# A change to a kernel

A Trainium2 kernel in raw Bass for eight cores. Each change is traced through the code before it is run; then its result is given, and at the end why.

## The inputs

From the reference program:

~~~python
kernel_name = 'mk_seq_postln_d1_jaxref_4096_555321'
def setup_inputs(seed: int = 0):
    np.random.seed(seed)
    _w = jnp.asarray
    def _L0_attn_setup():
        import jax, jax.numpy as jnp
        import numpy as np
        BLOCK_H = 32
        BLOCK_W = 32
        N_FEAT = 4096
        K_FEAT = 4096
        key = jax.random.key(seed)
        k1, k2, k3 = jax.random.split(key, 3)
        data = jax.random.normal(k1, (4, 1024, K_FEAT), dtype=jnp.float32)
        weight = jax.random.normal(k2, (N_FEAT, K_FEAT), dtype=jnp.float32) * 0.02
        nb, kb = (N_FEAT // BLOCK_H, K_FEAT // BLOCK_W)
        block_pattern = jax.random.randint(k3, (nb, kb), 0, 2, dtype=jnp.int32)
        mask = jnp.repeat(jnp.repeat(block_pattern, BLOCK_H, axis=0), BLOCK_W, axis=1)
        return {'data': data, 'weight': weight, 'mask': mask}
    _L0_attn_in = _L0_attn_setup()
    def _L0_ffn_setup():
        import jax, jax.numpy as jnp
        import numpy as np
        OUT, IN = (4096, 4096)
        PACKED = (OUT * IN + 1) // 2
        def _dequant_weight(weight_packed, scale, zero_point):
            low = (weight_packed & 15).astype(jnp.float32)
            high = (weight_packed >> 4 & 15).astype(jnp.float32)
            unpacked = jnp.stack([low, high], axis=1).reshape(-1)
            w = unpacked[:OUT * IN].reshape(OUT, IN)
            return (w - zero_point) * scale
        key = jax.random.key(seed)
        k1, k2, k3, k4, k5 = jax.random.split(key, 5)
        x = jax.random.normal(k1, (4, 2048, IN), dtype=jnp.float32)
        weight_packed = jax.random.randint(k2, (PACKED,), 0, 256, dtype=jnp.int32)
        scale = jax.random.uniform(k3, (OUT, 1), dtype=jnp.float32) * 0.01 + 0.0001
        zero_point = jax.random.uniform(k4, (OUT, 1), dtype=jnp.float32) * 8.0
        bias = jax.random.normal(k5, (OUT,), dtype=jnp.float32) * 0.02
        return {'x': x, 'weight_packed': weight_packed, 'scale': scale, 'zero_point': zero_point, 'bias': bias}
    _L0_ffn_in = _L0_ffn_setup()
    _d = {
        "L0_attn_data": _L0_attn_in["data"],
        "L0_attn_weight": _L0_attn_in["weight"],
        "L0_attn_mask": _L0_attn_in["mask"],
        "L0_ffn_weight_packed": _L0_ffn_in["weight_packed"],
        "L0_ffn_scale": _L0_ffn_in["scale"],
        "L0_ffn_zero_point": _L0_ffn_in["zero_point"],
        "L0_ffn_bias": _L0_ffn_in["bias"],
    }
    _x0 = _d["L0_attn_data"]
    _d["L0_attn_data"] = jax.random.normal(jax.random.fold_in(jax.random.key(seed), 1), (2, 4096, 4096), dtype=_x0.dtype)
    del _x0
    return _d
~~~

## The kernel

This version passes the check below. Parts that the changes do not touch are left out, as marked.

~~~python
import numpy as np
from contextlib import ExitStack
import concourse.bass as bass
import concourse.mybir as mybir
from concourse.bass_utils import run_bass_kernel_spmd
F32 = mybir.dt.float32
BF16 = mybir.dt.bfloat16
I32 = mybir.dt.int32
AF = mybir.ActivationFunctionType
ALU = mybir.AluOpType
AX = mybir.AxisListType
N_CORES = 8
KAPPA = 0.5 ** 0.5
def build_program(D, SC):
    assert D == 4096 and SC == 1024
    C = 32
    HW = 512
    NV0 = 1
    NCG = 8
    NCH = 8
    nc = bass.Bass("TRN2", target_bir_lowering=False,
                   dynamic_dma_scratch_size=1024)
    t_xk = nc.dram_tensor("xk", [NCG, 128, 4 * SC], F32, kind="ExternalInput")
    t_w0 = nc.dram_tensor("w0", [NCG, 128, 512 * NV0], F32, kind="ExternalInput")
    t_w1 = nc.dram_tensor("w1", [C - NV0, 2, 128, 2048], F32, kind="ExternalInput")
    t_mk = nc.dram_tensor("mk", [C, 2, 128, 2048], I32, kind="ExternalInput")
    t_pk = nc.dram_tensor("pk", [NCH, 8, 64, 2048], I32, kind="ExternalInput")
    t_szb = nc.dram_tensor("szb", [NCH, 3 * HW], F32, kind="ExternalInput")
    t_sh = nc.dram_tensor("sh", [128, 1], I32, kind="ExternalInput")
    t_out = nc.dram_tensor("out", [SC, D], F32, kind="ExternalOutput")
    with ExitStack() as st_:
        E = st_.enter_context
        xbuf = E(nc.sbuf_tensor("xbuf", [128, 2 * C * HW], BF16))
        hbuf = E(nc.sbuf_tensor("hbuf", [128, 2 * C * HW], BF16))
        ring = E(nc.sbuf_tensor("ring", [128, 20480], F32))
        acc = E(nc.sbuf_tensor("acc", [128, 3072], F32))
        ones = E(nc.sbuf_tensor("ones", [128, 128], F32))
        invd = E(nc.sbuf_tensor("invd", [128, 1], F32))
        one1 = E(nc.sbuf_tensor("one1", [128, 1], F32))
        epsk = E(nc.sbuf_tensor("epsk", [128, 1], F32))
        bmr = E(nc.sbuf_tensor("bmr", [128, 2 * 2 * C], F32))
        bm = E(nc.sbuf_tensor("bm", [128, 4 * C], F32))
        shs = E(nc.sbuf_tensor("shs", [128, 1], I32))
        epsc = E(nc.sbuf_tensor("epsc", [128, 1], F32))
        mv1 = E(nc.sbuf_tensor("mv1", [128, 16], F32))
        nv1 = E(nc.sbuf_tensor("nv1", [128, 8], F32))
        rr1 = E(nc.sbuf_tensor("rr1", [128, 8], F32))
        esum = E(nc.sbuf_tensor("esum", [128, 8], F32))
        st2 = E(nc.sbuf_tensor("st2", [128, 128], F32))
        red2 = E(nc.sbuf_tensor("red2", [128, 16], F32))
        mv2 = E(nc.sbuf_tensor("mv2", [128, 16], F32))
        nv2 = E(nc.sbuf_tensor("nv2", [128, 8], F32))
        rr2 = E(nc.sbuf_tensor("rr2", [128, 8], F32))
        nm2 = E(nc.sbuf_tensor("nm2", [128, 8], F32))
# ... lines 55 to 60 left out
        ps = [E(nc.psum_tensor("ps%d" % i, [128, HW], F32)) for i in range(8)]
        RB_WM, RB_WR, RB_MR = 0, 32768, 57344
        def f32_at(byte, n):
            return ring[:, byte // 4: byte // 4 + n]
        def i32_at(byte, n):
            return ring_i[:, byte // 4: byte // 4 + n]
        def bf_at(byte, n):
            return ring_bf[:, byte // 2: byte // 2 + n]
        def wm_w(v, c):
            o = 4096 * (v % 4) + 128 * c
            return ring_bf[:, o: o + 128]
        def xt(h, c):
            o = C * HW * h + HW * c
            return xbuf[:, o: o + HW]
        def ht(h, v):
            o = C * HW * h + HW * v
            return hbuf[:, o: o + HW]
        def slab(v):
            return bf_at(RB_WR + 1024 * v, HW) if v < 24 else bf_at(1024 * (v - 24), HW)
        def slab4(k):
            return bf_at(RB_WR + 4096 * k, 4 * HW) if k < 6 else bf_at(4096 * (k - 6), 4 * HW)
        def hct(j, n):
            o = 2 * D * (j // 2) + 2 * HW * n + j % 2
            return bass.AP(xbuf, o, [[2 * C * HW, 128], [2, HW]])
        def x2_cols(j, c0, cn):
            o = 2 * D * (j // 2) + 2 * c0 + j % 2
            return bass.AP(xbuf, o, [[2 * C * HW, 128], [2, cn]])
        def h_tok(h, v, j):
            o = C * HW * h + HW * v + 256 * (j // 2) + j % 2
            return bass.AP(hbuf, o, [[2 * C * HW, 128], [2, 128]])
        def acc_tok(o, j):
            return bass.AP(acc, o + 256 * (j // 2) + j % 2, [[3072, 128], [2, 128]])
        def stg_at(k):
            return 24576 // 4 + 1024 * (k % 2)
        def tmp(t):
            return f32_at(8192 + 2048 * t, HW)
        def fout(j, half):
            b = 16384 if j % 2 == 0 else RB_MR
            return f32_at(b + 8192 * half, 2048)
        def bcrow(n, r):
            o = 1536 * (n % 2) + HW * r
            return acc[:, o: o + HW]
        def acc_s(h):
            return acc[:, HW * h: HW * (h + 1)]
        def acc_q(h):
            return acc[:, SC + HW * h: SC + HW * (h + 1)]
        def acc_e(h):
            o = 2 * D * h + 3584
            return x_f[:, o: o + HW]
        def acc_e_tok(h, j):
            o = 2 * D * h + 3584 + 256 * (j // 2) + j % 2
            return bass.AP(x_f, o, [[C * HW, 128], [2, 128]])
        def sqb(i):
            return acc[:, 2 * SC + HW * (i % 2): 2 * SC + HW * (i % 2 + 1)]
        def junk(t):
            return bf_at(8192 + 2048 * t, HW)
        def idx(v, h):
            if v < C - 4:
                return 2 * v + h
            return 2 * (C - 4) + 4 * h + (v - (C - 4))
        vh = sorted(((v, h) for v in range(C) for h in range(2)), key=lambda a: idx(*a))
        def bank1(v, h):
            return (2 * v + h) % 8
        BANK2 = (2, 4, 6, 1, 5, 7, 0, 3)
        def sem(name):
            return E(nc.semaphore(name))
# ... lines 127 to 131 left out
        q_bc = [sem("q_rows%d" % i) for i in range(2)]
        q_tr = [sem("q_token_order%d" % i) for i in range(2 * NCH)]
        q_out = [sem("q_out%d" % i) for i in range(4)]
        s_cst = sem("s_constants")
        s_az = sem("s_acc_zeroed")
# ... lines 137 to 150 left out
        s_ln = sem("s_logvar1")
        s_r = sem("s_rstd1")
        s_cen = sem("s_h_centered")
        s_ea = sem("s_acc_centered")
        s_em = sem("s_centered_cols")
        s_es = sem("s_centered_sum")
        s_zs = sem("s_zero_scaled")
        s_tp = sem("s_h_blocks_turned")
        s_un = sem("s_unpacked")
        s_cast = sem("s_slab_cast")
        s_slab = sem("s_slab_free")
        s_g2 = sem("s_gemm2")
        s_a, s_b, s_c, s_x2 = sem("s_epi_scale"), sem("s_epi_zero"), sem("s_epi_res"), sem("s_epi_x2")
        s_q2 = sem("s_squares2")
        s_red2, s_mv2, s_nv2 = sem("s_sums2"), sem("s_means2"), sem("s_negvar2")
        s_ln2, s_r2, s_nm2 = sem("s_logvar2"), sem("s_rstd2"), sem("s_shift2")
        s_fa, s_fv = sem("s_final_scalar"), sem("s_final_vector")
        blk = E(nc.Block())
        @blk.sync
        def _(e):
            def load_mask(i):
                if i >= 3:
                    e.wait_ge(s_red, i - 2)
                e.dma_start(out=i32_at(RB_MR + 8192 * (i % 3), 2048),
                            in_=t_mk.ap()[i // 2, i % 2]).then_inc(q_m[i % 3], 16)
            def load_x(g):
                if g >= 4:
                    e.wait_ge(s_xc, g - 3)
                e.dma_start(out=hst[:, 4096 * (g % 4): 4096 * (g % 4 + 1)],
                            in_=t_xk.ap()[g]).then_inc(q_x[g % 4], 16)
            def load_w0(g):
                if g >= 3:
                    e.wait_ge(s_wf, g - 2)
                e.dma_start(out=f32_at(RB_WR + 8192 * (g % 3), 512 * NV0),
                            in_=t_w0.ap()[g]).then_inc(q_w[g % 3], 16)
            def load_w(v, j):
                i = NCG + 2 * (v - NV0) + j
                e.wait_ge(s_wf, i - 2)
                e.dma_start(out=f32_at(RB_WR + 8192 * (i % 3), 2048),
                            in_=t_w1.ap()[v - NV0, j]).then_inc(q_w[i % 3], 16)
            def load_rows(n):
                if n < 2:
                    e.wait_ge(s_st, 2)
                    e.wait_ge(s_mb, 2)
                    e.wait_ge(s_aq, 2 * C)
                else:
                    e.wait_ge(s_x2, 8 * (n - 1))
                e.dma_start(out=acc[:, 1536 * (n % 2): 1536 * (n % 2 + 1)],
                            in_=bass.AP(t_szb, 1536 * n, [[0, 128], [1, 1536]])
                            ).then_inc(q_bc[n % 2], 16)
            def move_h(n, h):
                k = 2 * n + h
                e.wait_ge(s_tp, k + 1)
                if n >= 7:
                    e.wait_ge(s_em, h + 1)
                o = stg_at(k)
                for a in range(4):
                    for b in range(4):
                        e.dma_start(
                            out=x_i[32 * b: 32 * b + 32, 2 * D * h: 2 * D * (h + 1)].rearrange(
                                "p (u n a w) -> p u n a w", u=2, n=NCH, a=4)[:, :, n, a, :],
                            in_=ring_i[32 * a: 32 * a + 32, o: o + 1024].rearrange(
                                "p (u b w) -> p u b w", u=2, b=4)[:, :, b, :]
                            ).then_inc(q_tr[k], 16)
            e.dma_start(out=shs[:], in_=t_sh.ap()).then_inc(q_sh, 16)
            for i in range(2 * NV0):
# ... lines 217 to 228 left out
            move_h(0, 1)
            for n in range(1, NCH):
                move_h(n, 0)
                if n >= 2:
                    load_rows(n)
                move_h(n, 1)
            for j in range(8):
                for half in range(2):
                    if j < 7:
                        e.wait_ge(s_fa, 2 * j + half + 1)
                    elif half == 0:
                        e.wait_ge(s_fv, 1)
                    else:
                        e.wait_ge(s_fa, 15)
                    e.dma_start(out=bass.AP(t_out, D * (256 * (j // 2) + j % 2) + 2048 * half,
                                            [[2 * D, 128], [1, 2048]]),
                                in_=fout(j, half)).then_inc(q_out[2 * (j % 2) + half], 16)
            for i in range(4):
                e.wait_ge(q_out[i], 64)
        @blk.gpsimd
        def _(e):
            e.memset(acc[:, 0: 2 * SC], 0.0).then_inc(s_az, 1)
            e.wait_ge(s_az, 1)
            def add_stats(i):
                v, h = vh[i]
                e.wait_ge(s_ev, i + 1)
                if v > 0:
                    e.wait_ge(s_as, idx(v - 1, h) + 1)
                e.tensor_tensor(acc_s(h), acc_s(h), ht(h, v), ALU.add).then_inc(s_as, 1)
                e.wait_ge(s_sq, i + 1)
                if v > 0:
                    e.wait_ge(s_aq, idx(v - 1, h) + 1)
                e.tensor_tensor(acc_q(h), acc_q(h), sqb(i), ALU.add).then_inc(s_aq, 1)
            def add_centered(h, v):
                e.wait_ge(s_cen, C * h + v + 1)
                if v == 1:
                    e.wait_ge(s_g1, 60 + 4 * h)
                    e.tensor_tensor(acc_e(h), ht(h, 0), ht(h, 1), ALU.add).then_inc(s_ea, 1)
                else:
                    e.wait_ge(s_ea, (C - 1) * h + v - 1)
                    e.tensor_tensor(acc_e(h), acc_e(h), ht(h, v), ALU.add).then_inc(s_ea, 1)
            def scale_zero(n):
                e.wait_ge(q_bc[n % 2], 16 * (n // 2 + 1))
                e.tensor_tensor(bcrow(n, 1), bcrow(n, 1), bcrow(n, 0), ALU.mult).then_inc(s_zs, 1)
            for i in range(2 * C - 4):
                add_stats(i)
            cuts = (1, 6, 11, 12, C)
            for t in range(4):
                add_stats(2 * C - 4 + t)
                for v in range(cuts[t], cuts[t + 1]):
                    add_centered(0, v)
            scale_zero(0)
            for v in range(1, C):
                add_centered(1, v)
            for n in range(1, NCH):
                scale_zero(n)
        @blk.vector
        def _(e):
            def reduce_mask(i):
                e.wait_ge(q_m[i % 3], 16 * (i // 3 + 1))
                src = i32_at(RB_MR + 8192 * (i % 3), 2048).rearrange("p (b n) -> p b n", b=2)
                e.tensor_reduce(bmr[:, 2 * i: 2 * i + 2], src, AX.X, ALU.add).then_inc(s_red, 1)
                e.wait_ge(s_red, i + 1)
                e.tensor_scalar(bm[:, 2 * i: 2 * i + 2], bmr[:, 2 * i: 2 * i + 2],
                                0.0, None, ALU.is_gt).then_inc(s_bm, 1)
            def cast_x(g):
                e.wait_ge(q_x[g % 4], 16 * (g // 4 + 1))
                dst = bass.AP(xbuf, 4 * g * HW,
                              [[2 * C * HW, 128], [HW, 4], [C * HW, 2], [1, HW]])
                src = hst[:, 4096 * (g % 4): 4096 * (g % 4 + 1)].rearrange(
                    "p (c h s) -> p c h s", h=2, s=HW)
                e.tensor_copy(dst, src).then_inc(s_xc, 1)
            def regroup_x(h, q):
                e.wait_ge(s_xc, NCG)
                o = C * HW // 2 * h + 64 * q
                pat = [[C * HW, 128], [1, 64], [HW // 2, C]]
                e.transpose(bass.AP(h_i, o, pat), bass.AP(x_i, o, pat)).then_inc(s_rt, 1)
            def evict(i):
                v, h = vh[i]
                e.wait_ge(s_g1, i + 1)
                e.wait_ge(s_rt, 4 * h + 4)
                e.tensor_tensor(ht(h, v), ps[bank1(v, h)][:, 0:HW], ht(h, v),
                                ALU.add).then_inc(s_ev, 1)
            def unpack(n, k):
                i = 8 * n + k
                e.wait_ge(q_pk[i % 3], 16 * (i // 3 + 1))
                t = i32_at(RB_MR + 8192 * (i % 3), 2048)
                e.tensor_scalar(t, t, shs[:, 0:1], 15, ALU.logical_shift_right,
                                ALU.bitwise_and).then_inc(s_un, 1)
            def center(h, v):
                e.wait_ge(s_mb, h + 1)
                m = ps[3 * h][:, 0:HW]
                if v == 0:
                    e.wait_ge(s_as, 60 + 4 * h)
                    e.wait_ge(s_sq, 60 + 4 * h)
                e.scalar_tensor_tensor(ht(h, v), ht(h, v), KAPPA, m, ALU.mult,
                                       ALU.subtract).then_inc(s_cen, 1)
            def turn_h(n, h):
                k = 2 * n + h
                e.wait_ge(s_cen, C * h + 4 * n + 4)
                if k < 2:
                    e.wait_ge(s_g1, 2 * C)
                else:
                    e.wait_ge(q_tr[k - 2], 256)
                e.transpose(bass.AP(ring_i, stg_at(k), [[20480, 128], [32, 4], [128, 8], [1, 32]]),
                            bass.AP(h_i, C * HW // 2 * h + HW // 2 * 4 * n,
                                    [[C * HW, 128], [256, 4], [32, 8], [1, 32]])
                            ).then_inc(s_tp, 1)
            def stats1(h):
                b = ps[2] if h == 0 else ps[5]
                e.wait_ge(s_st, h + 1)
                e.tensor_copy(mv1[:, 8 * h: 8 * h + 8], b[:, 0:8]).then_inc(s_sc, 1)
                e.wait_ge(s_sc, 3 * h + 1)
                e.tensor_tensor(nv1[:, 4 * h: 4 * h + 4], mv1[:, 8 * h: 8 * h + 4],
                                mv1[:, 8 * h: 8 * h + 4], ALU.mult).then_inc(s_sc, 1)
                e.wait_ge(s_sc, 3 * h + 2)
                e.tensor_tensor(nv1[:, 4 * h: 4 * h + 4], nv1[:, 4 * h: 4 * h + 4],
                                mv1[:, 8 * h + 4: 8 * h + 8], ALU.subtract).then_inc(s_sc, 1)
            def centered_sum(h):
                e.wait_ge(s_em, h + 1)
                b = ps[BANK2[4 * h]]
                e.tensor_copy(esum[:, 4 * h: 4 * h + 4], b[:, 0:4]).then_inc(s_es, 1)
            def epi_a(n, j, t):
                i = 8 * n + j
                e.wait_ge(s_g2, i + 1)
                e.wait_ge(q_bc[n % 2], 16 * (n // 2 + 1))
                if i < 4:
                    e.wait_ge(s_cen, 2 * C)
                else:
                    e.wait_ge(s_x2, i - 3)
                    e.wait_ge(s_q2, i - 3)
                e.tensor_tensor(tmp(t), ps[BANK2[j]][:, 0:HW], bcrow(n, 0),
                                ALU.mult).then_inc(s_a, 1)
            def epi_b(n, j, t):
                e.wait_ge(s_a, 8 * n + j + 1)
                e.wait_ge(s_es, j // 4 + 1)
                e.wait_ge(s_zs, n + 1)
                e.scalar_tensor_tensor(tmp(t), bcrow(n, 1), esum[:, j: j + 1], tmp(t),
                                       ALU.mult, ALU.subtract, reverse1=True).then_inc(s_b, 1)
            def epi_c(n, j, t):
                e.wait_ge(s_b, 8 * n + j + 1)
                e.wait_ge(q_tr[2 * n + j // 4], 256)
                e.tensor_tensor(tmp(t), tmp(t), hct(j, n), ALU.add).then_inc(s_c, 1)
            def epi_x2(n, j, t):
                e.wait_ge(s_c, 8 * n + j + 1)
                e.wait_ge(s_r, j // 4 + 1)
                e.scalar_tensor_tensor(hct(j, n), tmp(t), rr1[:, j: j + 1], bcrow(n, 2),
                                       ALU.mult, ALU.add,
                                       accum_out=st2[:, 16 * j + n: 16 * j + n + 1]
                                       ).then_inc(s_x2, 1)
            def stats2(j):
                e.wait_ge(s_q2, 8 * 7 + j + 1)
                e.wait_ge(s_x2, 8 * 7 + j + 1)
                e.tensor_reduce(red2[:, 2 * j: 2 * j + 2],
                                st2[:, 16 * j: 16 * j + 16].rearrange("p (k n) -> p k n", k=2),
                                AX.X, ALU.add).then_inc(s_red2, 1)
                e.wait_ge(s_red2, j + 1)
                e.tensor_scalar(mv2[:, 2 * j: 2 * j + 2], red2[:, 2 * j: 2 * j + 2],
                                1.0 / D, None, ALU.mult).then_inc(s_mv2, 1)
                e.wait_ge(s_mv2, j + 1)
                e.scalar_tensor_tensor(nv2[:, j: j + 1], mv2[:, 2 * j: 2 * j + 1],
                                       mv2[:, 2 * j: 2 * j + 1], mv2[:, 2 * j + 1: 2 * j + 2],
                                       ALU.mult, ALU.subtract).then_inc(s_nv2, 1)
            def shift2(j):
                e.wait_ge(s_r2, j + 1)
                e.tensor_scalar(nm2[:, j: j + 1], mv2[:, 2 * j: 2 * j + 1], rr2[:, j: j + 1],
                                -1.0, ALU.mult, ALU.mult).then_inc(s_nm2, 1)
            e.memset(ones[:], KAPPA / D).then_inc(s_cst, 1)
            e.memset(invd[:], 1.0 / D).then_inc(s_cst, 1)
            e.memset(one1[:], 1.0).then_inc(s_cst, 1)
            e.memset(epsk[:], 1e-5 * KAPPA * KAPPA).then_inc(s_cst, 1)
            e.memset(epsc[:], 1e-5).then_inc(s_cst, 1)
            for i in range(2 * NV0):
# ... lines 402 to 449 left out
            for v in range(9):
                center(0, v)
            evict(61)
            unpack(0, 6)
            unpack(0, 7)
            for v in range(9, 18):
                center(0, v)
            evict(62)
            stats1(0)
            for v in range(18, 27):
                center(0, v)
            evict(63)
            for v in range(27, C):
                center(0, v)
            stats1(1)
            turn_h(0, 0)
            for v in range(C):
                center(1, v)
            turn_h(0, 1)
            for n in range(NCH - 1):
                if n > 0:
                    for t in range(4):
                        epi_a(n - 1, 4 + t, t)
                unpack(n + 1, 0)
                unpack(n + 1, 1)
                unpack(n + 1, 2)
                if n == 1:
                    centered_sum(1)
                if n > 0:
                    for t in range(4):
                        epi_b(n - 1, 4 + t, t)
                    for t in range(4):
                        epi_c(n - 1, 4 + t, t)
                    for t in range(4):
                        epi_x2(n - 1, 4 + t, t)
                    turn_h(n, 1)
                for t in range(4):
                    epi_a(n, t, t)
                unpack(n + 1, 3)
                if n == 0:
                    centered_sum(0)
                for t in range(4):
                    epi_b(n, t, t)
                unpack(n + 1, 4)
                for t in range(4):
                    epi_c(n, t, t)
                unpack(n + 1, 5)
                for t in range(4):
                    epi_x2(n, t, t)
                unpack(n + 1, 6)
                unpack(n + 1, 7)
                turn_h(n + 1, 0)
            for t in range(4):
                epi_a(NCH - 2, 4 + t, t)
            for t in range(4):
                epi_b(NCH - 2, 4 + t, t)
            for t in range(4):
                epi_c(NCH - 2, 4 + t, t)
            for t in range(4):
                epi_x2(NCH - 2, 4 + t, t)
            n = NCH - 1
            turn_h(n, 1)
            for j in range(8):
                epi_a(n, j, j % 4)
                epi_b(n, j, j % 4)
                epi_c(n, j, j % 4)
                epi_x2(n, j, j % 4)
                stats2(j)
                shift2(j)
            e.wait_ge(s_nm2, 8)
            e.wait_ge(q_out[2], 48)
            e.tensor_scalar(fout(7, 0), x2_cols(7, 0, 2048), rr2[:, 7:8], nm2[:, 7:8],
                            ALU.mult, ALU.add).then_inc(s_fv, 1)
        @blk.scalar
        def _(e):
            def mask_w0(cg):
                e.wait_ge(q_w[cg % 3], 16 * (cg // 3 + 1))
                e.wait_ge(s_bm, 2 * NV0)
                for v in range(NV0):
                    for b in range(4):
                        src = f32_at(RB_WR + 8192 * (cg % 3) + 512 * (4 * v + b), 128
                                     ).rearrange("p (c n) -> p c n", n=32)
                        dst = bass.AP(ring_bf, 4096 * v + 512 * cg + 32 * b,
                                      [[40960, 128], [128, 4], [1, 32]])
                        i = e.mul(dst, src, bm[:, 4 * v + b: 4 * v + b + 1])
                i.then_inc(s_wf, 1)
            def mask_w(v):
# ... lines 537 to 539 left out
                for j in range(2):
                    w = NCG + 2 * (v - NV0) + j
                    e.wait_ge(q_w[w % 3], 16 * (w // 3 + 1))
                    for b in range(4):
                        src = f32_at(RB_WR + 8192 * (w % 3) + 2048 * b, 512
                                     ).rearrange("p (c n) -> p c n", n=32)
                        dst = bass.AP(ring_bf, 4096 * (v % 4) + 2048 * j + 32 * b,
                                      [[40960, 128], [128, 16], [1, 32]])
                        i = e.mul(dst, src, bm[:, 4 * v + b: 4 * v + b + 1])
                    i.then_inc(s_wf, 1)
            def square(i):
                v, h = vh[i]
                e.wait_ge(s_ev, i + 1)
                if i >= 2:
                    e.wait_ge(s_aq, i - 1)
                e.activation(sqb(i), ht(h, v), AF.Square).then_inc(s_sq, 1)
            def load_packed(i):
                if i < 3:
                    e.wait_ge(s_red, 2 * C)
                else:
                    e.wait_ge(s_cast, i - 2)
                e.dma_start(out=i32_at(RB_MR + 8192 * (i % 3), 2048),
                            in_=bass.AP(t_pk, i * 64 * 2048,
                                        [[2048, 64], [0, 2], [1, 2048]])
                            ).then_inc(q_pk[i % 3], 16)
            def cast(n, k):
                i = 8 * n + k
                e.wait_ge(s_un, i + 1)
                if n == 0:
                    e.wait_ge(s_wf, NCG + 2 * (C - NV0))
                    if k >= 6:
                        e.wait_ge(s_g1, 61)
                elif k < 7:
                    e.wait_ge(s_slab, 7 * (n - 1) + k + 1)
                else:
                    e.wait_ge(s_g2, 8 * n)
                e.copy(slab4(k), i32_at(RB_MR + 8192 * (i % 3), 2048)).then_inc(s_cast, 1)
                if i + 3 < 8 * NCH:
                    load_packed(i + 3)
            def rstd1(h):
                e.wait_ge(s_sc, 3 * h + 3)
                e.activation(nv1[:, 4 * h: 4 * h + 4], nv1[:, 4 * h: 4 * h + 4], AF.Ln,
                             bias=epsk[:], scale=-KAPPA * KAPPA).then_inc(s_ln, 1)
                e.wait_ge(s_ln, h + 1)
                e.activation(rr1[:, 4 * h: 4 * h + 4], nv1[:, 4 * h: 4 * h + 4], AF.Exp,
                             scale=-0.5).then_inc(s_r, 1)
            def square2(n, j):
                e.wait_ge(s_x2, 8 * n + j + 1)
                e.activation(junk(j % 4), hct(j, n), AF.Square,
                             accum_out=st2[:, 16 * j + 8 + n: 16 * j + 9 + n]).then_inc(s_q2, 1)
            e.wait_ge(s_cst, 5)
            for cg in range(NCG):
                mask_w0(cg)
            for v in range(NV0, 5):
                mask_w(v)
# ... lines 595 to 619 left out
            rstd1(1)
            for n in range(NCH - 1):
                if n > 0:
                    for t in range(4):
# ... lines 624 to 630 left out
            for t in range(4):
                square2(NCH - 2, 4 + t)
            for j in range(8):
                square2(NCH - 1, j)
                e.wait_ge(s_nv2, j + 1)
                e.activation(nv2[:, j: j + 1], nv2[:, j: j + 1], AF.Ln,
                             bias=epsc[:], scale=-1.0).then_inc(s_ln2, 1)
                e.wait_ge(s_ln2, j + 1)
                e.activation(rr2[:, j: j + 1], nv2[:, j: j + 1], AF.Exp,
                             scale=-0.5).then_inc(s_r2, 1)
                e.wait_ge(s_nm2, j + 1)
                for half in range(2):
                    if j == 7 and half == 0:
                        continue
                    if j == 0 and half == 1:
                        e.wait_ge(q_tr[14], 256)
                        e.wait_ge(q_tr[15], 256)
                    if j == 1:
                        e.wait_ge(s_cast, 64)
                    if j >= 2:
                        e.wait_ge(q_out[2 * (j % 2) + half], 16 * (j // 2))
                    e.activation(fout(j, half), x2_cols(j, 2048 * half, 2048), AF.Identity,
                                 bias=nm2[:, j: j + 1], scale=rr2[:, j: j + 1]).then_inc(s_fa, 1)
        @blk.tensor
        def _(e):
            def g1(v, c, h):
                i = e.matmul(ps[bank1(v, h)][:, 0:HW], wm_w(v, c), xt(h, c),
                             start=(c == 0), stop=(c == C - 1), skip_group_check=True)
                if c == C - 1:
                    i.then_inc(s_g1, 1)
            def run1(v, h):
                if v >= 4:
                    e.wait_ge(s_ev, idx(v - 4, h) + 1)
                for c in range(C):
                    if h == 0 and c % 16 == 0:
                        e.wait_ge(s_wf, NCG + 2 * (v - NV0) + c // 16 + 1)
                    g1(v, c, h)
            def mean_bcast(h):
                e.wait_ge(s_as, 60 + 4 * h)
                e.matmul(ps[3 * h][:, 0:HW], ones[:], acc_s(h), start=True, stop=True,
                         skip_group_check=True).then_inc(s_mb, 1)
            def stat_cols(h):
                b = ps[2] if h == 0 else ps[5]
                e.wait_ge(s_aq, 60 + 4 * h)
                for k in range(2):
                    for j in range(4):
                        i = e.matmul(b[:, 4 * k + j: 4 * k + j + 1],
                                     acc_tok(SC * k + HW * h, j),
                                     invd[:, 0:1], start=True, stop=True,
                                     skip_group_check=True)
                i.then_inc(s_st, 1)
            def sum_cols(h):
                b = ps[BANK2[4 * h]]
                e.wait_ge(s_ea, (C - 1) * (h + 1))
                e.wait_ge(s_a, 4 * h + 1)
                for j in range(4):
                    i = e.matmul(b[:, j: j + 1], acc_e_tok(h, j),
                                 one1[:], start=True, stop=True, skip_group_check=True)
                i.then_inc(s_em, 1)
            def g2(n, j, v):
                h = j // 4
                i = e.matmul(ps[BANK2[j]][:, 0:HW], h_tok(h, v, j % 4), slab(v),
                             start=(v == 0), stop=(v == C - 1), skip_group_check=True)
                if v == C - 1:
                    i.then_inc(s_g2, 1)
                return i
# ... lines 697 to 717 left out
            for n in range(NCH - 1):
                for g in range(2):
                    for v in range(C):
                        if g == 0 and v % 4 == 0:
                            e.wait_ge(s_cast, 8 * n + v // 4 + 1)
                        if n == 0:
                            e.wait_ge(s_cen, C * g + v + 1)
                        for t in range(4):
                            j = 4 * g + t
                            if v == 0:
                                if n > 0:
                                    e.wait_ge(s_a, 8 * (n - 1) + j + 1)
                                    if n == 1 and t == 0:
                                        e.wait_ge(s_es, g + 1)
                                elif g == 0:
                                    e.wait_ge(s_sc, 1)
                                    e.wait_ge(s_ev, 61)
                                else:
                                    e.wait_ge(s_sc, 4)
                                    e.wait_ge(s_ev, 64)
                                    if t == 3:
                                        e.wait_ge(s_cen, 2 * C)
                            i = g2(n, j, v)
                        if g == 1 and v % 4 == 3 and v < C - 1:
                            i.then_inc(s_slab, 1)
                        if n == 0 and g == 0 and v == 5:
                            mean_bcast(1)
                        if n == 0 and g == 0 and v == 9:
                            stat_cols(1)
                        if n == 0 and g == 1 and v == 8:
                            sum_cols(0)
                        if n == 1 and g == 0 and v == 22:
                            sum_cols(1)
            n = NCH - 1
            for j in range(8):
                e.wait_ge(s_a, 8 * (n - 1) + j + 1)
                for v in range(C):
                    if j == 0 and v % 4 == 0:
                        e.wait_ge(s_cast, 8 * n + v // 4 + 1)
                    g2(n, j, v)
    return nc
def host_prepare(D, SC, x, W, mask, packed, scale, zp, bias, n_cores):
    C = 32
# ... lines 761 to 772 left out
    szb = np.ascontiguousarray(
        np.stack([scale.reshape(-1), zp.reshape(-1), bias.reshape(-1)]).reshape(3, 8, 4, 4, 32).transpose(1, 0, 3, 2, 4)
    ).reshape(8, 1536).astype(np.float32, copy=False)
    sh = np.ascontiguousarray(((np.arange(128) % 2) * 4).astype(np.int32).reshape(128, 1))
# ... lines 777 to 785 left out
def kernel(L0_attn_data, L0_attn_weight, L0_attn_mask, L0_ffn_weight_packed,
           L0_ffn_scale, L0_ffn_zero_point, L0_ffn_bias):
    D = L0_attn_weight.shape[0]
    B, S, _ = L0_attn_data.shape
    SC = B * S // N_CORES
# ... lines 791 to 802 left out
~~~

## The check

Each version is built for the chip and then run in the instruction-level simulator with its race detector on. The run must end, and the outputs must be finite and agree with the reference within bounds. A version can fail by a data race, a semaphore race, a deadlock, NaN or inf, wrong values, a read of memory that it has not written, or a refusal by the build. The simulator fills memory that was never written with NaN and refuses most reads of bytes that still belong to an earlier tile. The race detector takes semaphore waits and drains, with what follows from them, as order. Queue order serves between TensorE's matmuls and transposes, except in the row-tile case below; on another engine it does not order a compute instruction's write after an earlier compute instruction's read, whatever the distance. It also counts as data races, when nothing orders them, two engines on one PSUM bank and 32-partition quadrant, reads included; two matmuls from different row tiles of one tiling mode into one bank and quadrant; and two Pool instructions in which different Q7 cores both read or both write the same 16 partitions, the cores being counted from each operand's start partition. A wait on an engine's compute instruction covers its earlier compute instructions. Most reads of SBUF or PSUM bytes last written under another tensor's name are refused, padding included.

## Change 1, to the kernel above

~~~diff
--- before.py
+++ after.py
@@ -97,6 +97,8 @@
         def fout(j, half):
             b = 16384 if j % 2 == 0 else RB_MR
             return f32_at(b + 8192 * half, 2048)
+        def out_cols(j, c0, cn):
+            return bass.AP(t_out, D * (256 * (j // 2) + j % 2) + c0, [[2 * D, 128], [1, cn]])
         def bcrow(n, r):
             o = 1536 * (n % 2) + HW * r
             return acc[:, o: o + HW]
@@ -112,6 +114,10 @@
             return bass.AP(x_f, o, [[C * HW, 128], [2, 128]])
         def sqb(i):
             return acc[:, 2 * SC + HW * (i % 2): 2 * SC + HW * (i % 2 + 1)]
+        def ures(n, j):
+            return f32_at(16384 + 2048 * (j % 4), HW) if n < NCH - 1 else tmp(2 + j % 2)
+        def tslot(n, j):
+            return j % 4 if n < NCH - 1 else j % 2
         def junk(t):
             return bf_at(8192 + 2048 * t, HW)
         def idx(v, h):
@@ -160,7 +166,7 @@
         s_cast = sem("s_slab_cast")
         s_slab = sem("s_slab_free")
         s_g2 = sem("s_gemm2")
-        s_a, s_b, s_c, s_x2 = sem("s_epi_scale"), sem("s_epi_zero"), sem("s_epi_res"), sem("s_epi_x2")
+        s_a, s_b, s_c, s_x2 = sem("s_epi_scaled"), sem("s_epi_zero"), sem("s_epi_res"), sem("s_epi_x2")
         s_q2 = sem("s_squares2")
         s_red2, s_mv2, s_nv2 = sem("s_sums2"), sem("s_means2"), sem("s_negvar2")
         s_ln2, s_r2, s_nm2 = sem("s_logvar2"), sem("s_rstd2"), sem("s_shift2")
@@ -232,19 +238,20 @@
                 if n >= 2:
                     load_rows(n)
                 move_h(n, 1)
-            for j in range(8):
+            for j in range(7):
                 for half in range(2):
-                    if j < 7:
-                        e.wait_ge(s_fa, 2 * j + half + 1)
-                    elif half == 0:
+                    if j == 6 and half == 0:
                         e.wait_ge(s_fv, 1)
                     else:
-                        e.wait_ge(s_fa, 15)
-                    e.dma_start(out=bass.AP(t_out, D * (256 * (j // 2) + j % 2) + 2048 * half,
-                                            [[2 * D, 128], [1, 2048]]),
+                        e.wait_ge(s_fa, 2 * j + half + 1 if j < 6 else 13)
+                    e.dma_start(out=out_cols(j, 2048 * half, 2048),
                                 in_=fout(j, half)).then_inc(q_out[2 * (j % 2) + half], 16)
+            for q in range(2):
+                e.wait_ge(s_fv, 2 + q)
+                e.dma_start(out=out_cols(7, 1024 * q, 1024),
+                            in_=fout(7, 0)[:, 1024 * q: 1024 * (q + 1)]).then_inc(q_out[2], 16)
             for i in range(4):
-                e.wait_ge(q_out[i], 64)
+                e.wait_ge(q_out[i], 64 if i < 2 else 80)
         @blk.gpsimd
         def _(e):
             e.memset(acc[:, 0: 2 * SC], 0.0).then_inc(s_az, 1)
@@ -348,34 +355,53 @@
                 e.wait_ge(s_em, h + 1)
                 b = ps[BANK2[4 * h]]
                 e.tensor_copy(esum[:, 4 * h: 4 * h + 4], b[:, 0:4]).then_inc(s_es, 1)
-            def epi_a(n, j, t):
+            def epi_scale(n, j):
                 i = 8 * n + j
                 e.wait_ge(s_g2, i + 1)
                 e.wait_ge(q_bc[n % 2], 16 * (n // 2 + 1))
-                if i < 4:
-                    e.wait_ge(s_cen, 2 * C)
-                else:
+                e.wait_ge(s_r, j // 4 + 1)
+                if n == NCH - 1:
+                    e.wait_ge(s_q2, 8 * n if j < 2 else i - 1)
+                elif i >= 4:
+                    e.wait_ge(s_q2, i - 3)
+                e.scalar_tensor_tensor(tmp(tslot(n, j)), ps[BANK2[j]][:, 0:HW], rr1[:, j: j + 1],
+                                       bcrow(n, 0), ALU.mult, ALU.mult).then_inc(s_a, 1)
+            def epi_zero(n, j):
+                i = 8 * n + j
+                if n == NCH - 1 and j < 2:
+                    e.wait_ge(s_q2, 8 * n)
+                elif n == NCH - 1:
+                    e.wait_ge(s_x2, i - 1)
+                elif i >= 4:
                     e.wait_ge(s_x2, i - 3)
-                    e.wait_ge(s_q2, i - 3)
-                e.tensor_tensor(tmp(t), ps[BANK2[j]][:, 0:HW], bcrow(n, 0),
-                                ALU.mult).then_inc(s_a, 1)
-            def epi_b(n, j, t):
-                e.wait_ge(s_a, 8 * n + j + 1)
                 e.wait_ge(s_es, j // 4 + 1)
                 e.wait_ge(s_zs, n + 1)
-                e.scalar_tensor_tensor(tmp(t), bcrow(n, 1), esum[:, j: j + 1], tmp(t),
+                e.wait_ge(q_tr[2 * n + j // 4], 256)
+                e.scalar_tensor_tensor(ures(n, j), bcrow(n, 1), esum[:, j: j + 1], hct(j, n),
                                        ALU.mult, ALU.subtract, reverse1=True).then_inc(s_b, 1)
-            def epi_c(n, j, t):
+            def epi_res(n, j):
                 e.wait_ge(s_b, 8 * n + j + 1)
-                e.wait_ge(q_tr[2 * n + j // 4], 256)
-                e.tensor_tensor(tmp(t), tmp(t), hct(j, n), ALU.add).then_inc(s_c, 1)
-            def epi_x2(n, j, t):
+                e.wait_ge(s_r, j // 4 + 1)
+                e.scalar_tensor_tensor(ures(n, j), ures(n, j), rr1[:, j: j + 1], bcrow(n, 2),
+                                       ALU.mult, ALU.add).then_inc(s_c, 1)
+            def epi_x2(n, j):
+                e.wait_ge(s_a, 8 * n + j + 1)
                 e.wait_ge(s_c, 8 * n + j + 1)
-                e.wait_ge(s_r, j // 4 + 1)
-                e.scalar_tensor_tensor(hct(j, n), tmp(t), rr1[:, j: j + 1], bcrow(n, 2),
+                e.scalar_tensor_tensor(hct(j, n), tmp(tslot(n, j)), 1.0, ures(n, j),
                                        ALU.mult, ALU.add,
                                        accum_out=st2[:, 16 * j + n: 16 * j + n + 1]
                                        ).then_inc(s_x2, 1)
+            def scale_group(n, g):
+                for j in range(4 * g, 4 * g + 4):
+                    epi_scale(n, j)
+            def residual_group(n, g):
+                for j in range(4 * g, 4 * g + 4):
+                    epi_zero(n, j)
+                for j in range(4 * g, 4 * g + 4):
+                    epi_res(n, j)
+            def x2_group(n, g):
+                for j in range(4 * g, 4 * g + 4):
+                    epi_x2(n, j)
             def stats2(j):
                 e.wait_ge(s_q2, 8 * 7 + j + 1)
                 e.wait_ge(s_x2, 8 * 7 + j + 1)
@@ -384,15 +410,17 @@
                                 AX.X, ALU.add).then_inc(s_red2, 1)
                 e.wait_ge(s_red2, j + 1)
                 e.tensor_scalar(mv2[:, 2 * j: 2 * j + 2], red2[:, 2 * j: 2 * j + 2],
-                                1.0 / D, None, ALU.mult).then_inc(s_mv2, 1)
+                                -1.0 / D, None, ALU.mult).then_inc(s_mv2, 1)
                 e.wait_ge(s_mv2, j + 1)
                 e.scalar_tensor_tensor(nv2[:, j: j + 1], mv2[:, 2 * j: 2 * j + 1],
                                        mv2[:, 2 * j: 2 * j + 1], mv2[:, 2 * j + 1: 2 * j + 2],
-                                       ALU.mult, ALU.subtract).then_inc(s_nv2, 1)
-            def shift2(j):
+                                       ALU.mult, ALU.add).then_inc(s_nv2, 1)
+            def finish_cols(j, c0, cn):
                 e.wait_ge(s_r2, j + 1)
-                e.tensor_scalar(nm2[:, j: j + 1], mv2[:, 2 * j: 2 * j + 1], rr2[:, j: j + 1],
-                                -1.0, ALU.mult, ALU.mult).then_inc(s_nm2, 1)
+                e.wait_ge(q_out[2 * (j % 2)], 48)
+                e.tensor_scalar(fout(j, 0)[:, c0: c0 + cn], x2_cols(j, c0, cn),
+                                mv2[:, 2 * j: 2 * j + 1], rr2[:, j: j + 1],
+                                ALU.add, ALU.mult).then_inc(s_fv, 1)
             e.memset(ones[:], KAPPA / D).then_inc(s_cst, 1)
             e.memset(invd[:], 1.0 / D).then_inc(s_cst, 1)
             e.memset(one1[:], 1.0).then_inc(s_cst, 1)
@@ -461,65 +489,55 @@
             evict(63)
             for v in range(27, C):
                 center(0, v)
-            stats1(1)
+            for v in range(C):
+                if v == 16:
+                    stats1(1)
+                center(1, v)
             turn_h(0, 0)
-            for v in range(C):
-                center(1, v)
             turn_h(0, 1)
             for n in range(NCH - 1):
                 if n > 0:
-                    for t in range(4):
-                        epi_a(n - 1, 4 + t, t)
+                    scale_group(n - 1, 1)
                 unpack(n + 1, 0)
                 unpack(n + 1, 1)
                 unpack(n + 1, 2)
                 if n == 1:
                     centered_sum(1)
+                    residual_group(0, 1)
                 if n > 0:
-                    for t in range(4):
-                        epi_b(n - 1, 4 + t, t)
-                    for t in range(4):
-                        epi_c(n - 1, 4 + t, t)
-                    for t in range(4):
-                        epi_x2(n - 1, 4 + t, t)
+                    x2_group(n - 1, 1)
                     turn_h(n, 1)
-                for t in range(4):
-                    epi_a(n, t, t)
+                    residual_group(n, 0)
+                scale_group(n, 0)
                 unpack(n + 1, 3)
                 if n == 0:
                     centered_sum(0)
-                for t in range(4):
-                    epi_b(n, t, t)
+                    residual_group(0, 0)
                 unpack(n + 1, 4)
-                for t in range(4):
-                    epi_c(n, t, t)
+                x2_group(n, 0)
                 unpack(n + 1, 5)
-                for t in range(4):
-                    epi_x2(n, t, t)
                 unpack(n + 1, 6)
                 unpack(n + 1, 7)
                 turn_h(n + 1, 0)
-            for t in range(4):
-                epi_a(NCH - 2, 4 + t, t)
-            for t in range(4):
-                epi_b(NCH - 2, 4 + t, t)
-            for t in range(4):
-                epi_c(NCH - 2, 4 + t, t)
-            for t in range(4):
-                epi_x2(NCH - 2, 4 + t, t)
+                if n > 0:
+                    residual_group(n, 1)
             n = NCH - 1
+            scale_group(n - 1, 1)
+            x2_group(n - 1, 1)
             turn_h(n, 1)
+            epi_zero(n, 0)
+            epi_res(n, 0)
             for j in range(8):
-                epi_a(n, j, j % 4)
-                epi_b(n, j, j % 4)
-                epi_c(n, j, j % 4)
-                epi_x2(n, j, j % 4)
+                epi_scale(n, j)
+                epi_x2(n, j)
+                if j < 7:
+                    epi_zero(n, j + 1)
+                    epi_res(n, j + 1)
                 stats2(j)
-                shift2(j)
-            e.wait_ge(s_nm2, 8)
-            e.wait_ge(q_out[2], 48)
-            e.tensor_scalar(fout(7, 0), x2_cols(7, 0, 2048), rr2[:, 7:8], nm2[:, 7:8],
-                            ALU.mult, ALU.add).then_inc(s_fv, 1)
+                if j == 6:
+                    finish_cols(6, 0, 2048)
+            finish_cols(7, 0, 1024)
+            finish_cols(7, 1024, 1024)
         @blk.scalar
         def _(e):
             def mask_w0(cg):
@@ -585,7 +603,7 @@
                              scale=-0.5).then_inc(s_r, 1)
             def square2(n, j):
                 e.wait_ge(s_x2, 8 * n + j + 1)
-                e.activation(junk(j % 4), hct(j, n), AF.Square,
+                e.activation(junk(tslot(n, j)), hct(j, n), AF.Square,
                              accum_out=st2[:, 16 * j + 8 + n: 16 * j + 9 + n]).then_inc(s_q2, 1)
             e.wait_ge(s_cst, 5)
             for cg in range(NCG):
@@ -638,19 +656,36 @@
                 e.wait_ge(s_ln2, j + 1)
                 e.activation(rr2[:, j: j + 1], nv2[:, j: j + 1], AF.Exp,
                              scale=-0.5).then_inc(s_r2, 1)
+                e.wait_ge(s_r2, j + 1)
+                e.mul(nm2[:, j: j + 1], rr2[:, j: j + 1],
+                      mv2[:, 2 * j: 2 * j + 1]).then_inc(s_nm2, 1)
                 e.wait_ge(s_nm2, j + 1)
-                for half in range(2):
-                    if j == 7 and half == 0:
-                        continue
-                    if j == 0 and half == 1:
-                        e.wait_ge(q_tr[14], 256)
-                        e.wait_ge(q_tr[15], 256)
+                if j < 6:
                     if j == 1:
                         e.wait_ge(s_cast, 64)
-                    if j >= 2:
-                        e.wait_ge(q_out[2 * (j % 2) + half], 16 * (j // 2))
-                    e.activation(fout(j, half), x2_cols(j, 2048 * half, 2048), AF.Identity,
-                                 bias=nm2[:, j: j + 1], scale=rr2[:, j: j + 1]).then_inc(s_fa, 1)
+                    for half in range(2):
+                        if j == 0 and half == 1:
+                            e.wait_ge(q_tr[14], 256)
+                            e.wait_ge(q_tr[15], 256)
+                        if j >= 2:
+                            e.wait_ge(q_out[2 * (j % 2) + half], 16 * (j // 2))
+                        e.activation(fout(j, half), x2_cols(j, 2048 * half, 2048), AF.Identity,
+                                     bias=nm2[:, j: j + 1],
+                                     scale=rr2[:, j: j + 1]).then_inc(s_fa, 1)
+                elif j == 6:
+                    e.wait_ge(q_out[1], 48)
+                    e.activation(fout(6, 1), x2_cols(6, 2048, 2048), AF.Identity,
+                                 bias=nm2[:, 6:7], scale=rr2[:, 6:7]).then_inc(s_fa, 1)
+                else:
+                    e.wait_ge(q_out[3], 48)
+                    for q in range(2):
+                        e.activation(fout(7, 1)[:, 1024 * q: 1024 * (q + 1)],
+                                     x2_cols(7, 2048 + 1024 * q, 1024), AF.Identity,
+                                     bias=nm2[:, 7:8], scale=rr2[:, 7:8]).then_inc(s_fa, 1)
+            for q in range(2):
+                e.wait_ge(s_fa, 14 + q)
+                e.dma_start(out=out_cols(7, 2048 + 1024 * q, 1024),
+                            in_=fout(7, 1)[:, 1024 * q: 1024 * (q + 1)]).then_inc(q_out[3], 16)
         @blk.tensor
         def _(e):
             def g1(v, c, h):
@@ -746,7 +781,7 @@
                             stat_cols(1)
                         if n == 0 and g == 1 and v == 8:
                             sum_cols(0)
-                        if n == 1 and g == 0 and v == 22:
+                        if n == 1 and g == 0 and v == 30:
                             sum_cols(1)
             n = NCH - 1
             for j in range(8):
~~~

### Trace

1. Hunks in order.
- `out_cols`: DRAM output pattern helper.
- `ures`, `tslot`: ring bytes 16384 + 2048*(j%4) for n < 7, `tmp(2 + j%2)` for n = 7; tmp and junk slots become j%2 for n = 7.
- A semaphore string is renamed.
- Sync tail: outputs 0..6, then two quarter DMAs of row group 7; final counts 64 and 80.
- Vector: `epi_a/b/c/x2` become `epi_scale/zero/res/x2`; `stats2` signs flip; `shift2` becomes `finish_cols`.
- Vector order: `stats1(1)` moves into `center(1, ·)`, `turn_h(0,0)` after it; residual groups are placed anew.
- Scalar: junk slot, `nm2` by `e.mul`, split outputs, two DMAs.
- PE: `sum_cols(1)` from v = 22 to v = 30.

2. Arithmetic. Formerly (ps·scale − zs·esum + h)·rr1 + bias. Now tmp = ps·rr1·scale; ures = h − zs·esum through `reverse1=True`, then ures·rr1 + bias; the sum is `tmp*1.0 + ures`. These agree, and op1 with `accum_out` is still add. In `stats2`, mv2 holds −mean and −E[x²]; nv2 = mean² − E[x²] = −var, which `scale=-1.0` expects. nm2 = rr2·(−mean), and `finish_cols` gives (x − mean)·rr2. All match.

3. Does ures overlay live bytes? Bytes 16384..24575 were weight slot 2 in GEMM 1. tmp ends at 16384, staging begins at 24576, late slabs occupy 0..8191. The first write, `epi_zero(0,0)`, waits `s_es` ≥ 1, set after `s_em`, which PE raises in `sum_cols(0)` after every GEMM 1 matmul; `turn_h(0,0)` also waited `s_g1` 64. Final outputs use these bytes for even j: scalar's `fout(0,0)` follows `s_nv2` ≥ 1, a Vector instruction after `x2_group(6,1)`. So the last ures read there is covered.

4. Vector hazards. Reuse of ures for n < 7: `s_x2` ≥ i−3 covers the reader i−4. Reuse of tmp: `s_q2` ≥ i−3 covers square i−4, which itself waited on that x2, so dropping the direct `s_x2` wait loses nothing. The removed `s_cen` 2C guarded no tmp byte; the first tmp write follows `s_g2` ≥ 1, hence GEMM 1. `epi_res` waits `s_b`, and `epi_x2` waits both `s_a` and `s_c`. The hct write after the `epi_zero` read is ordered because `s_c` i+1 covers earlier Vector instructions. The Trainium skill warns that same-engine read-after-write needs a semaphore; these chains have one.

5. n = 7 slots. For j < 2, `s_q2` ≥ 56 frees all four tmp slots. For j = 2, i = 58: tmp waits `s_q2` ≥ 57 (square of j = 0), ures waits `s_x2` ≥ 57. For j = 7 the values are 62 and 62, matching j = 5. Scalar's junk goes into slot j%2 only after `s_x2` i+1, so tmp has been read.

6. Counter order. s_a: (0,0..3), (0,4..7), (1,0..3), ... , (6,4..7), then 56..63 singly. s_b and s_c: group (0,0) in trip 0; trip 1 does (0,1), (1,0), (1,1); trip 6 ends with (6,1); then 56 onward. s_x2 has the same ascending order, so every threshold names the intended item.

7. Can the earlier residuals block? In trip n, `residual_group(n,0)` needs `q_tr[2n]`, whose turn ended trip n−1, and `s_zs` n+1. `load_rows(n)` sits before `move_h(n,1)` and needs `s_x2` 8(n−1), reached by trip n−1. `residual_group(n,1)` at the trip's end needs `q_tr[2n+1]`, turned earlier in the trip, and `s_x2` at most 8n+4, just issued. Row buffer n%2 is reloaded after x2 of n−2, which follows all its residual readers. bcrow 2 read by `epi_res` is ordered through `s_zs`, since Pool waited `q_bc`.

8. `epi_scale` now waits `s_r`. `rstd1(1)` is printed just before scalar's loop; `rstd1(0)` lies in omitted lines. Its dependence is `s_sc` 3, from `stats1(0)`, long before. `s_r` counts rise in h order under `s_ln` h+1, and `rstd1(1)` precedes the loop in which square2 waits on x2. No printed producer depends on the later unpacks.

9. Moving `stats1(1)`: `center(1,0..15)` needs `s_mb` 2 (PE n = 0, g = 0, v = 5), and stats needs `stat_cols(1)` at v = 9. Those trips need s_cen ≤ 10 and s_cast ≤ 3. PE's g = 1 waits `s_sc` 4 before overwriting bank 5, and bank 3 waits `s_cen` 64. Pool reaches `add_stats(63)` after centered columns up to 11 of h = 0, all issued. No cycle, and both banks stay guarded.

10. `sum_cols(1)` at v = 30 now lies behind `s_cast` 16, instead of 14. Does cast 15 need anything after `centered_sum(1)`? That cast waits `s_un` 16, from trip 0, and `s_g2` 8. Scalar placement is partly omitted, but `unpack(2,2)` precedes `centered_sum(1)` and reads load 18, issued by `cast(1,7)`; so the old passing order already demanded this cast first. Bank 5 is free by `s_a` ≥ 5, and `s_es` 2 guards its reuse at g = 1.

11. Output tail. s_fa: 12 for j < 6, then 13, 14, 15. s_fv: 1, 2, 3. Each fout reuse waits 48 on its own q_out: index 0 by Vector j = 6, index 1 and 3 by scalar, index 2 by Vector j = 7. Totals: 64, 64, 48+32, 48+32, equal to the final waits. Quarter DMAs cannot fill an earlier 48, since they follow the write that waited for it. Vector stalls at j = 6 for q_out[0] 48 only on scalar's j = 4 output, issued without later Vector work.

12. Scalar's mv2 read follows `s_nv2`, and rr2 is waited with `s_r2` on both engines. `x2_cols` reads follow `s_r2`, hence stats and all x2 writes. Operands are legal: one PSUM input in `epi_scale`, fp32 column scalars, and a scalar-queue DMA as already used.

13. Forecast: a pass is expected. The riskiest new access is ures over old weight slot 2 and later fout; `e.wait_ge(s_es, j // 4 + 1)` closes the front and `e.wait_ge(s_nv2, j + 1)` the back. The residual doubt lies in the omitted scalar and sync lines.

Verdict before the run: it passes the check (chance of passing: 85 in 100).

### Result

The version passed the check.

## Why change 1 passed

A near version failed with a data race:

~~~text
RaceCondition: Single-core race (core 0)
READ(rr2) without proper synchronization with prior op WRITE(rr2) which is Activation instruction #535, but this READ is only synchronized with Activation instructions through #534.
Prior Instruction I-4187 : ACT Activation out=[dt.float32@rr2_set:[[8, 128], [1, 1]]] in=[dt.float32@nv2_set:[[8, 128], [1, 1]], 0, -0.5, 0] func=ActivationFunctionType.Exp  update:S[s_rstd2]++1
Current Instruction I-4188 : ACT Activation out=[dt.float32@nm2_set:[[8, 128], [1, 1]]] in=[dt.float32@rr2_set:[[8, 128], [1, 1]], 0, dt.float32@mv2_set:[[16, 128], [1, 1]], 0] func=ActivationFunctionType.Identity  update:S[s_shift2]++1
~~~

From that version to this one:

~~~diff
--- before.py
+++ after.py
@@ -657,4 +657,5 @@
                 e.activation(rr2[:, j: j + 1], nv2[:, j: j + 1], AF.Exp,
                              scale=-0.5).then_inc(s_r2, 1)
+                e.wait_ge(s_r2, j + 1)
                 e.mul(nm2[:, j: j + 1], rr2[:, j: j + 1],
                       mv2[:, 2 * j: 2 * j + 1]).then_inc(s_nm2, 1)
~~~

The reciprocal deviation is where this most easily breaks. `shift2` made `nm2` on Vector after its own `e.wait_ge(s_r2, j + 1)`. The change moves that product to scalar, directly behind the Exp that writes `rr2`, so producer and consumer share one queue.

The line that keeps it right is scalar's `e.wait_ge(s_r2, j + 1)` before `e.mul(nm2...`. The near version lacks only that line. Its message names the pair: I-4187, the Exp writing `rr2` and raising `s_rstd2`, and I-4188, the Identity reading `rr2` with `mv2` as scale. The reader was synchronized only through #534, likely the Ln covered by `s_ln2`; the write is #535.

The deciding rule comes from the message and the stated check: outside TensorE, issue order does not make a finished write visible; a wait does. The Trainium skill's page "VectorE: DVE Perf Modes" measured such stale reads on Vector, and a ScalarE accumulator output used as the next `scale`. This exact Exp-to-data-input pair on a chip is not run.

`mv2` is covered by `s_nv2`, and `nm2` by `e.wait_ge(s_nm2, j + 1)` before the outputs. The new ring overlays hold through `s_es`, `s_q2`, `s_x2`, `s_nv2` and `q_out`.

The trace in hindsight. The forecast was right. Step 12 decided it: "rr2 is waited with `s_r2` on both engines" is the near version's fault, closed by the new scalar wait. Step 13 ranked `ures` as riskiest; that closure holds, but the near version broke elsewhere.

Step 11 is false in "Each fout reuse waits 48": for j = 2 to 5 scalar waits `16 * (j // 2)`, so 16 at j = 2, 3 and 32 at j = 4, 5; 48 belongs to j = 6, 7. The final counts 64 and 80 recount correctly.

Step 7 is inexact in "whose turn ended trip n−1": `turn_h(0, 0)` stands before the loop, and from trip 1 on `residual_group(n, 1)` follows `turn_h(n + 1, 0)` and ends the trip. The turn is still issued before the residual group that needs it, so the step's conclusion stands.

Steps 8 and 10 rested partly on left-out scalar lines, the place of `rstd1(0)` and of the casts. The pass settles both for the simulator, and the left-out-lines doubt in step 13.

To carry over. When a small product moves from Vector to the scalar queue right behind the activation that makes its input, check for a wait on that activation's own semaphore between the two, since queue order does not supply it.
